# Start times of the first batch's causal convolution in the hand-timed emission schedule

A Trainium2 kernel in Tile, reviewed for correctness before it was run.

## The reference

~~~python
import numpy as np
import jax
import jax.numpy as jnp
def _softmax(x, axis=-1):
    return jax.nn.softmax(x, axis=axis)
def _gelu(x):
    return jax.nn.gelu(x, approximate=True)
def _silu(x):
    return jax.nn.silu(x)
def _sigmoid(x):
    return jax.nn.sigmoid(x)
def _layernorm(x, axis=-1, eps=1e-05):
    m = jnp.mean(x, axis=axis, keepdims=True)
    v = jnp.var(x, axis=axis, keepdims=True)
    return (x - m) / jnp.sqrt(v + eps)
def _scatter_add(tgt, idx, src, axis=0):
    return tgt.at[idx].add(src)
def _segment_sum(src, seg, n):
    return jax.ops.segment_sum(src, seg, n)
kernel_name = 'mk_prb_d1_jaxref_r4_004917'
def setup_inputs(seed: int=0):
    np.random.seed(seed)
    _w = jnp.asarray
    def _L0_attn_setup():
        import jax, jax.numpy as jnp
        from jax import lax
        import numpy as np
        DIM = 256
        HID = 384
        K = 4
        C_CONST = 8.0
        def _hawk_forward(x, Wg, Wi, conv_w, conv_b, lru_Wi, lru_bi, lru_Wg, lru_bg, lam, Wo):
            H = Wg.shape[0]
            k = conv_w.shape[-1]
            gate = jnp.einsum('bsd,hd->bsh', x, Wg)
            u = jnp.einsum('bsd,hd->bsh', x, Wi)
            y = lax.conv_general_dilated(u.transpose(0, 2, 1), conv_w, window_strides=(1,), padding=[(k - 1, 0)], dimension_numbers=('NCH', 'OIH', 'NCH'), feature_group_count=H) + conv_b[None, :, None]
            y = y.transpose(0, 2, 1)
            ig = jax.nn.sigmoid(jnp.einsum('bsh,gh->bsg', y, lru_Wi) + lru_bi)
            rg = jax.nn.sigmoid(jnp.einsum('bsh,gh->bsg', y, lru_Wg) + lru_bg)
            alpha = jnp.exp(-C_CONST * jax.nn.softplus(lam) * rg)
            beta = jnp.sqrt(1.0 - alpha ** 2 + 1e-06)
            xbeta = beta * ig * y
            def combine(c1, c2):
                a1, b1 = c1
                a2, b2 = c2
                return (a1 * a2, a2 * b1 + b2)
            _, h = lax.associative_scan(combine, (alpha, xbeta), axis=1)
            return jnp.einsum('bsh,dh->bsd', jax.nn.gelu(gate, approximate=False) * h, Wo)
        key = jax.random.key(seed)
        ks = jax.random.split(key, 12)
        d, h = (DIM, HID)
        x = jax.random.normal(ks[0], (4, 1024, d), dtype=jnp.float32)
        Wg = jax.random.normal(ks[1], (h, d), dtype=jnp.float32) * d ** (-0.5)
        Wi = jax.random.normal(ks[2], (h, d), dtype=jnp.float32) * d ** (-0.5)
        conv_w = jax.random.normal(ks[3], (h, 1, K), dtype=jnp.float32) * (1.0 / K) ** 0.5
        conv_b = jax.random.normal(ks[4], (h,), dtype=jnp.float32) * 0.02
        lru_Wi = jax.random.normal(ks[5], (h, h), dtype=jnp.float32) * h ** (-0.5)
        lru_bi = jnp.zeros((h,), dtype=jnp.float32)
        lru_Wg = jax.random.normal(ks[6], (h, h), dtype=jnp.float32) * h ** (-0.5)
        lru_bg = jnp.zeros((h,), dtype=jnp.float32)
        lam = jnp.linspace(-4.323, -9.0, h, dtype=jnp.float32)
        Wo = jax.random.normal(ks[7], (d, h), dtype=jnp.float32) * h ** (-0.5)
        return {'x': x, 'Wg': Wg, 'Wi': Wi, 'conv_w': conv_w, 'conv_b': conv_b, 'lru_Wi': lru_Wi, 'lru_bi': lru_bi, 'lru_Wg': lru_Wg, 'lru_bg': lru_bg, 'lam': lam, 'Wo': Wo}
    _L0_attn_in = _L0_attn_setup()
    def _L0_ffn_setup():
        import jax, jax.numpy as jnp
        import numpy as np
        DIM = 256
        def _reference_tuple_inner(x, W_r, W_k, W_v, mu_r, mu_k):
            B, T, C = x.shape
            x_prev = jnp.concatenate([jnp.zeros((B, 1, C), x.dtype), x[:, :-1, :]], axis=1)
            xr = mu_r * x + (1.0 - mu_r) * x_prev
            xk = mu_k * x + (1.0 - mu_k) * x_prev
            r = jax.nn.sigmoid(jnp.einsum('btc,dc->btd', xr, W_r))
            k = jnp.einsum('btc,dc->btd', xk, W_k)
            k_act = jnp.square(jax.nn.relu(k))
            out = r * jnp.einsum('btc,dc->btd', k_act, W_v)
            new_state = x[:, -1, :]
            return (out, new_state)
        key = jax.random.key(seed)
        ks = jax.random.split(key, 6)
        B, T, C = (8, 512, DIM)
        x = jax.random.normal(ks[0], (B, T, C), dtype=jnp.float32)
        s = 1.0 / np.sqrt(C)
        W_r = jax.random.uniform(ks[1], (C, C), jnp.float32, -s, s)
        W_k = jax.random.uniform(ks[2], (C, C), jnp.float32, -s, s)
        W_v = jax.random.uniform(ks[3], (C, C), jnp.float32, -s, s)
        mu_r = jax.random.uniform(ks[4], (C,), jnp.float32)
        mu_k = jax.random.uniform(ks[5], (C,), jnp.float32)
        return {'x': x, 'W_r': W_r, 'W_k': W_k, 'W_v': W_v, 'mu_r': mu_r, 'mu_k': mu_k}
    _L0_ffn_in = _L0_ffn_setup()
    _d = {'L0_attn_x': _L0_attn_in['x'], 'L0_attn_Wg': _L0_attn_in['Wg'], 'L0_attn_Wi': _L0_attn_in['Wi'], 'L0_attn_conv_w': _L0_attn_in['conv_w'], 'L0_attn_conv_b': _L0_attn_in['conv_b'], 'L0_attn_lru_Wi': _L0_attn_in['lru_Wi'], 'L0_attn_lru_bi': _L0_attn_in['lru_bi'], 'L0_attn_lru_Wg': _L0_attn_in['lru_Wg'], 'L0_attn_lru_bg': _L0_attn_in['lru_bg'], 'L0_attn_lam': _L0_attn_in['lam'], 'L0_attn_Wo': _L0_attn_in['Wo'], 'L0_ffn_W_r': _L0_ffn_in['W_r'], 'L0_ffn_W_k': _L0_ffn_in['W_k'], 'L0_ffn_W_v': _L0_ffn_in['W_v'], 'L0_ffn_mu_r': _L0_ffn_in['mu_r'], 'L0_ffn_mu_k': _L0_ffn_in['mu_k']}
    _x0 = _d['L0_attn_x']
    _d['L0_attn_x'] = jax.random.normal(jax.random.fold_in(jax.random.key(seed), 1), (8, 1024, 256), dtype=_x0.dtype)
    del _x0
    return _d
def reference(L0_attn_x, L0_attn_Wg, L0_attn_Wi, L0_attn_conv_w, L0_attn_conv_b, L0_attn_lru_Wi, L0_attn_lru_bi, L0_attn_lru_Wg, L0_attn_lru_bg, L0_attn_lam, L0_attn_Wo, L0_ffn_W_r, L0_ffn_W_k, L0_ffn_W_v, L0_ffn_mu_r, L0_ffn_mu_k):
    def _L0_attn_ref(x, Wg, Wi, conv_w, conv_b, lru_Wi, lru_bi, lru_Wg, lru_bg, lam, Wo):
        import jax, jax.numpy as jnp
        from jax import lax
        import numpy as np
        DIM = 256
        HID = 384
        K = 4
        C_CONST = 8.0
        def _hawk_forward(x, Wg, Wi, conv_w, conv_b, lru_Wi, lru_bi, lru_Wg, lru_bg, lam, Wo):
            H = Wg.shape[0]
            k = conv_w.shape[-1]
            gate = jnp.einsum('bsd,hd->bsh', x, Wg)
            u = jnp.einsum('bsd,hd->bsh', x, Wi)
            y = lax.conv_general_dilated(u.transpose(0, 2, 1), conv_w, window_strides=(1,), padding=[(k - 1, 0)], dimension_numbers=('NCH', 'OIH', 'NCH'), feature_group_count=H) + conv_b[None, :, None]
            y = y.transpose(0, 2, 1)
            ig = jax.nn.sigmoid(jnp.einsum('bsh,gh->bsg', y, lru_Wi) + lru_bi)
            rg = jax.nn.sigmoid(jnp.einsum('bsh,gh->bsg', y, lru_Wg) + lru_bg)
            alpha = jnp.exp(-C_CONST * jax.nn.softplus(lam) * rg)
            beta = jnp.sqrt(1.0 - alpha ** 2 + 1e-06)
            xbeta = beta * ig * y
            def combine(c1, c2):
                a1, b1 = c1
                a2, b2 = c2
                return (a1 * a2, a2 * b1 + b2)
            _, h = lax.associative_scan(combine, (alpha, xbeta), axis=1)
            return jnp.einsum('bsh,dh->bsd', jax.nn.gelu(gate, approximate=False) * h, Wo)
        return _hawk_forward(x, Wg, Wi, conv_w, conv_b, lru_Wi, lru_bi, lru_Wg, lru_bg, lam, Wo)
    def _L0_ffn_ref(x, W_r, W_k, W_v, mu_r, mu_k):
        import jax, jax.numpy as jnp
        import numpy as np
        DIM = 256
        def _reference_tuple_inner(x, W_r, W_k, W_v, mu_r, mu_k):
            B, T, C = x.shape
            x_prev = jnp.concatenate([jnp.zeros((B, 1, C), x.dtype), x[:, :-1, :]], axis=1)
            xr = mu_r * x + (1.0 - mu_r) * x_prev
            xk = mu_k * x + (1.0 - mu_k) * x_prev
            r = jax.nn.sigmoid(jnp.einsum('btc,dc->btd', xr, W_r))
            k = jnp.einsum('btc,dc->btd', xk, W_k)
            k_act = jnp.square(jax.nn.relu(k))
            out = r * jnp.einsum('btc,dc->btd', k_act, W_v)
            new_state = x[:, -1, :]
            return (out, new_state)
        return _reference_tuple_inner(x, W_r, W_k, W_v, mu_r, mu_k)[0]
    x = L0_attn_x
    xn = _layernorm(x, axis=-1)
    x = x + _L0_attn_ref(xn, L0_attn_Wg, L0_attn_Wi, L0_attn_conv_w, L0_attn_conv_b, L0_attn_lru_Wi, L0_attn_lru_bi, L0_attn_lru_Wg, L0_attn_lru_bg, L0_attn_lam, L0_attn_Wo) + _L0_ffn_ref(xn, L0_ffn_W_r, L0_ffn_W_k, L0_ffn_W_v, L0_ffn_mu_r, L0_ffn_mu_k)
    return x
_drawn_inputs = setup_inputs
def setup_inputs(seed=0):
    import zlib
    import numpy as np
    out = dict(_drawn_inputs(seed))
    spreads = {'L0_attn_lru_bi': (0.0, 0.662), 'L0_attn_lru_bg': (0.0, 0.8)}
    factors = {'L0_ffn_W_r': 3.364, 'L0_ffn_mu_r': 6.77}
    for name, (base, spread) in spreads.items():
        noise = np.random.default_rng([zlib.crc32(name.encode()), seed]).standard_normal(out[name].shape)
        drawn = base * np.exp(spread * noise) if base else spread * noise
        out[name] = jnp.asarray(drawn.astype(out[name].dtype))
    for name, factor in factors.items():
        out[name] = (out[name] * factor).astype(out[name].dtype)
    return out
~~~

## The kernel before

This version read memory that it had not written, or went out of bounds:

~~~text
RuntimeError: Attempt to read data for sbuf tensor u_80 (id: 25) accessed memory that's partially uninitialized
~~~

~~~python
from contextlib import ExitStack
import concourse.bass as bass
import concourse.tile as tile
from concourse import mybir
from concourse._compat import with_exitstack
from concourse.masks import make_identity
F32 = mybir.dt.float32
AF = mybir.ActivationFunctionType
ALU = mybir.AluOpType
P = 128
NT = 512
K = 4
LN_EPS = 1e-5
BETA_EPS = 1e-6
HC = 3
DC = 2
COL_CONV_W = 0
COL_CONV_B = COL_CONV_W + K * HC
COL_BI = COL_CONV_B + HC
COL_BG = COL_BI + HC
COL_LAM = COL_BG + HC
COL_MU_R = COL_LAM + HC
COL_MU_K = COL_MU_R + DC
COLS = COL_MU_K + DC
@with_exitstack
def kernel_body(
    ctx: ExitStack,
    tc: tile.TileContext,
    x: bass.AP,
    params: bass.AP,
    w_g: bass.AP,
    w_i: bass.AP,
    lru_wi: bass.AP,
    lru_wg: bass.AP,
    w_o: bass.AP,
    w_r: bass.AP,
    w_k: bass.AP,
    w_v: bass.AP,
    out: bass.AP,
):
    nc = tc.nc
    B, S, D = x.shape
    TT = S // P
    HALVES = [slice(h * NT, (h + 1) * NT) for h in range(2)]
    assert S == 2 * NT
    const = ctx.enter_context(tc.tile_pool(name="const", bufs=1))
    psum = ctx.enter_context(tc.tile_pool(name="psum", bufs=1, space=bass.MemoryType.PSUM))
    def fixed(name, shape, dtype=F32):
        return const.tile([P] + shape, dtype, tag=name, name=name)
    weights, sums = {}, {}
    par = fixed("par", [COLS])
    half_b = fixed("half_b", [2 * HC])
    mu_rest = fixed("mu_rest", [2 * DC])
    ident = fixed("ident", [P])
    ln_eps = fixed("ln_eps", [1])
    beta_eps = fixed("beta_eps", [1])
    xs = [fixed(f"x{n}", [TT, D]) for n in range(2)]
    ress = [fixed(f"res{n}", [TT, D]) for n in range(2)]
    mvs = [fixed(f"mv{n}", [TT, nc.vector.BN_AGGR_DIM]) for n in range(3)]
    st = fixed("st", [TT, nc.vector.BN_STATS_DIM])
    stds = [fixed(f"std{n}", [TT]) for n in range(2)]
    xnT = fixed("xnT", [DC, S + 1])
    mixes = {"k": fixed("xk", [DC, S]), "r": fixed("xr", [DC, S])}
    u = fixed("u", [HC, S + K - 1])
    y = fixed("y", [HC, S])
    gs = [fixed(f"g{n}", [HC, S]) for n in range(2)]
    tr, ti, q = fixed("tr", [HC, S]), fixed("ti", [HC, S]), fixed("q", [HC, S])
    xsum = fixed("xsum", [4, NT])
    ysum = fixed("ysum", [4, NT])
    tf = xsum.rearrange("p a b -> p (a b)").rearrange("p (t d) -> p t d", d=D)
    def key_home(s):
        home = ysum.rearrange("p a b -> p (a b)") if s < B - 1 else xs[0].rearrange("p t d -> p (t d)")
        return home.rearrange("p (c s) -> p c s", s=S)
    fives = [fixed(f"five{n}", [NT]) for n in range(3)]
    banks = [psum.tile([P, NT], F32, tag=f"bank{n}", name=f"bank{n}") for n in range(8)]
    warm = fives[0].bitcast(mybir.dt.bfloat16)[:, 0:NT]
    free = list(range(8))
    five_next = [0]
    def take():
        return free.pop(0)
    def give(b):
        free.append(b)
    def column(c):
        return par[:, c : c + 1]
    def load_weight(engine, name, src):
        weights[name] = fixed(f"w_{name}", list(src.shape)[1:])
        engine.dma_start(weights[name], src)
    def decay_rate():
        lam = par[:, COL_LAM : COL_LAM + HC]
        e, z, z2, s, sp, rate = (fixed(f"sp_{n}", [HC]) for n in ("e", "z", "z2", "s", "sp", "rate"))
        nc.scalar.activation(e, lam, AF.Abs)
        nc.scalar.activation(e, e, AF.Exp, scale=-1.0)
        nc.vector.tensor_scalar(z, e, 2.0, None, ALU.add)
        nc.vector.reciprocal(z, z)
        nc.vector.tensor_tensor(z, z, e, ALU.mult)
        nc.vector.tensor_tensor(z2, z, z, ALU.mult)
        nc.vector.tensor_scalar(s, z2, 1.0 / 19.0, None, ALU.mult)
        for n in range(17, 1, -2):
            nc.vector.scalar_tensor_tensor(s, s, 1.0 / n, z2, ALU.add, ALU.mult)
        nc.vector.scalar_tensor_tensor(s, s, 1.0, z, ALU.add, ALU.mult)
        nc.vector.tensor_scalar(sp, lam, 0.0, None, ALU.max)
        nc.vector.scalar_tensor_tensor(sp, s, 2.0, sp, ALU.mult, ALU.add)
        nc.vector.tensor_scalar(rate, sp, -4.0, None, ALU.mult)
        return rate
    U_GROUPS = [(("i", 0), ("i", 1)), (("i", 2), ("g", 0)), (("g", 1), ("g", 2))]
    L_GROUPS = [(("lg", 0), ("lg", 1)), (("lg", 2), ("li", 0)), (("li", 1), ("li", 2))]
    def block(row, c):
        w, m = row
        return weights[w][:, c, m * P : (m + 1) * P]
    def weight_sums(engine, group):
        top, low = group
        s = fixed(f"s_{top[0]}{top[1]}", [4, P])
        engine.tensor_tensor(s[:, 0, :], block(low, 0), block(low, 1), ALU.add)
        engine.tensor_tensor(s[:, 2, :], block(top, 0), block(low, 0), ALU.subtract)
        engine.tensor_tensor(s[:, 1, :], s[:, 0, :], block(top, 0), ALU.subtract)
        engine.tensor_tensor(s[:, 3, :], block(top, 1), s[:, 1, :], ALU.subtract)
        sums[group] = s
    def token_sums(dst, b11, b12, b21, b22, pair=None):
        nc.gpsimd.tensor_tensor(dst[:, 0, :], b12, b11, ALU.subtract)
        nc.gpsimd.tensor_tensor(dst[:, 2, :], b22, dst[:, 0, :], ALU.subtract)
        nc.gpsimd.tensor_tensor(dst[:, 1, :], b22, b12, ALU.subtract)
        nc.gpsimd.tensor_tensor(dst[:, 3, :], b21, dst[:, 2, :], ALU.subtract)
    def product(b, lhsT, rhs, start=False):
        nc.tensor.matmul(banks[b], lhsT, rhs, start=start, stop=True, skip_group_check=True)
    steps = []
    clock = [0.0]
    end_of = {}
    def at(t, f, *args):
        steps.append((t, len(steps), f, args))
    def pe(name, length, f, *args):
        at(clock[0], f, *args)
        clock[0] += length
        end_of[name] = clock[0]
    def now():
        return clock[0]
    class Group:
        def __init__(self, name, group, chunk, tsum, out, third=None):
            self.name, self.group, self.chunk, self.tsum = name, group, chunk, tsum
            self.out, self.third = out, third
            self.bank = {}
        def step(self, n):
            top, low = self.group
            S, T, chunk, third = sums.get(self.group), self.tsum, self.chunk, self.third
            bank = self.bank
            extra = 1 if third else 0
            def s1():
                bank["A"], bank["C"] = take(), take()
                product(bank["A"], block(top, 0), chunk(0, 0), start=True)
                product(bank["C"], sums[self.group][:, 0, :], T[:, 0, :], start=True)
            def seed():
                bank["B"] = take()
                nc.scalar.copy(banks[bank["B"]], banks[bank["A"]])
            def five():
                self.five = fives[five_next[0] % 3]
                five_next[0] += 1
                nc.scalar.copy(self.five, banks[bank["C"]])
            def s2():
                product(bank["A"], block(top, 1), chunk(1, 0))
                if third:
                    product(bank["A"], block(top, 2), third(0))
                product(bank["B"], sums[self.group][:, 1, :], T[:, 2, :])
            def fork_c():
                nc.vector.tensor_tensor(banks[bank["C"]], banks[bank["B"]], self.five, ALU.add)
            def s3():
                product(bank["B"], sums[self.group][:, 2, :], T[:, 1, :])
                product(bank["C"], sums[self.group][:, 3, :], chunk(1, 1))
                if third:
                    product(bank["C"], block(top, 2), third(1))
            def fork_d():
                if third:
                    bank["D"] = take()
                    d = banks[bank["D"]]
                else:
                    d = self.out(1, 1, None)
                nc.vector.tensor_tensor(d, banks[bank["B"]], self.five, ALU.add)
            def s4():
                product(bank["B"], block(low, 1), T[:, 3, :])
                if third:
                    product(bank["B"], block(low, 2), third(0))
            def s5():
                product(bank["D"], block(low, 2), third(1))
            def evict(key, r, h):
                self.out(r, h, banks[bank[key]])
                give(bank[key])
            t = now()
            if n == 1:
                pe(f"{self.name}.1", 2, s1)
                at(t + 1.1, seed)
                at(t + 2.1, five)
            elif n == 2:
                pe(f"{self.name}.2", 2 + extra, s2)
                at(t + 1.1 + extra, evict, "A", 0, 0)
                at(now() + 0.1, fork_c)
                self.after_c = now() + 0.1
            elif n == 3:
                assert t > self.after_c
                pe(f"{self.name}.3", 2 + extra, s3)
                at(t + 1.1, fork_d)
                self.after_d = t + 1.1
                at(now() + 0.1, evict, "C", 0, 1)
                if not third:
                    at(t + 2.0, self.out, 1, 1, "sbuf")
            elif n == 4:
                assert t > self.after_d
                pe(f"{self.name}.4", 1 + extra, s4)
                at(now() + 0.1, evict, "B", 1, 0)
            else:
                assert t > self.after_d
                pe(f"{self.name}.5", 1, s5)
                at(now() + 0.1, evict, "D", 1, 1)
    def u_out(s):
        g = gs[s % 2]
        def place(gi, r, h, src):
            w, m = U_GROUPS[gi][r]
            if w == "i":
                dst = u[:, m, K - 1 + h * NT : K - 1 + (h + 1) * NT]
                if src is None:
                    return dst
                if not isinstance(src, str):
                    nc.scalar.copy(dst, src)
            else:
                dst = g[:, m, HALVES[h]]
                if src is None:
                    return dst
                nc.scalar.activation(dst, dst if isinstance(src, str) else src, AF.Gelu)
        return place
    def l_out(gi, r, h, src):
        w, m = L_GROUPS[gi][r]
        dst, b = (tr, HC) if w == "lg" else (ti, 0)
        nc.scalar.activation(
            dst[:, m, HALVES[h]], src, AF.Tanh, bias=half_b[:, b + m : b + m + 1], scale=0.5
        )
    def u_group(s, gi):
        place = u_out(s)
        return Group(
            f"u{gi}_{s}",
            U_GROUPS[gi],
            lambda c, h: xnT[:, c, 1 + h * NT : 1 + (h + 1) * NT],
            xsum,
            lambda r, h, src: place(gi, r, h, src),
        )
    def l_group(s, gi):
        return Group(
            f"l{gi}_{s}",
            L_GROUPS[gi],
            lambda c, h: y[:, c, HALVES[h]],
            ysum,
            lambda r, h, src: l_out(gi, r, h, src),
            third=lambda h: y[:, 2, HALVES[h]],
        )
    def load(s, t, n):
        nc.sync.dma_start(
            xs[s % 2][:, t : t + n, :],
            x[s, t * P : (t + n) * P, :].rearrange("(t p) d -> p t d", p=P),
        )
    def load_again(s):
        nc.sync.dma_start(ress[s % 2], x[s].rearrange("(t p) d -> p t d", p=P))
    def stats(s, t, n):
        for a in range(t, t + n):
            nc.vector.bn_stats(st[:, a, :], xs[s % 2][:, a, :])
        for a in range(t, t + n):
            nc.vector.bn_aggr(mvs[s % 3][:, a, :], st[:, a, :])
    def deviation(s, t=0, n=TT):
        nc.scalar.activation(
            stds[s % 2][:, t : t + n], mvs[s % 3][:, t : t + n, 1], AF.Sqrt, bias=ln_eps
        )
    def inverse(s, t, n):
        r, m = stds[s % 2][:, t : t + n], mvs[s % 3][:, t : t + n, 0]
        nc.vector.reciprocal(r, r)
        nc.vector.scalar_tensor_tensor(m, m, -1.0, r, ALU.mult, ALU.mult)
    def normalize(s, t, n, engine=None):
        for a in range(t, t + n):
            xa = xs[s % 2][:, a, :]
            r, m = stds[s % 2][:, a : a + 1], mvs[s % 3][:, a, 0:1]
            if engine is nc.vector:
                nc.vector.tensor_scalar(xa, xa, r, m, ALU.mult, ALU.add)
            else:
                nc.scalar.activation(xa, xa, AF.Identity, bias=m, scale=r)
    def transposes(s, c, h):
        b = take()
        for t in range(4):
            nc.tensor.matmul(
                banks[b][:, t * P : (t + 1) * P],
                xs[s % 2][:, 4 * h + t, c * P : (c + 1) * P],
                ident,
                is_transpose=True,
                start=(t == 0),
                stop=True,
                skip_group_check=True,
            )
        tbank[s, c, h] = b
    tbank = {}
    def put_transposed(s, c, h):
        b = tbank.pop((s, c, h))
        nc.scalar.copy(xnT[:, c, 1 + h * NT : 1 + (h + 1) * NT], banks[b])
        give(b)
    def x_sums():
        def half(c, h):
            return xnT[:, c, 1 + h * NT : 1 + (h + 1) * NT]
        token_sums(xsum, half(0, 0), half(0, 1), half(1, 0), half(1, 1))
    def y_sums():
        def half(c, h):
            return y[:, c, HALVES[h]]
        token_sums(ysum, half(0, 0), half(0, 1), half(1, 0), half(1, 1))
    MU = {"k": COL_MU_K, "r": COL_MU_R}
    def mix_before(which, c):
        n = MU[which] - COL_MU_R + c
        nc.scalar.activation(
            mixes[which][:, c, :], xnT[:, c, 0:S], AF.Copy, scale=mu_rest[:, n : n + 1]
        )
    def mix(which, c):
        dst = mixes[which][:, c, :]
        nc.vector.scalar_tensor_tensor(
            dst, xnT[:, c, 1 : S + 1], column(MU[which] + c), dst, ALU.mult, ALU.add
        )
    def key(m, h):
        b = take()
        for c in range(DC):
            product(b, block(("k", m), c), mixes["k"][:, c, HALVES[h]], start=(c == 0))
        kbank[m, h] = b
    kbank = {}
    def key_relu(s, m, h):
        ka = key_home(s)
        b = kbank.pop((m, h))
        nc.scalar.activation(ka[:, m, HALVES[h]], banks[b], AF.Relu)
        give(b)
    def key_square(s, h):
        ka = key_home(s)
        nc.scalar.activation(ka[:, :, HALVES[h]], ka[:, :, HALVES[h]], AF.Square)
    def by_token(w, lhs, t, chunks):
        b = take()
        for j in range(2):
            for c in range(chunks):
                nc.tensor.matmul(
                    banks[b][:, j * D : (j + 1) * D],
                    lhs[:, c, (t + j) * P : (t + j + 1) * P],
                    weights[w][:, c, :],
                    start=(j == 0 and c == 0),
                    stop=True,
                    skip_group_check=True,
                )
        return b
    token_bank = {}
    def two_tiles(b):
        return banks[b].rearrange("p (j d) -> p j d", j=2)
    def r_product(t):
        token_bank["r", t] = by_token("r", mixes["r"], t, DC)
    def r_tanh(t):
        b = token_bank.pop(("r", t))
        nc.scalar.activation(tf[:, t : t + 2, :], two_tiles(b), AF.Tanh, scale=0.5)
        give(b)
    def v_product(s, t):
        token_bank["v", t] = by_token("v", key_home(s), t, DC)
    def value(t):
        b = token_bank.pop(("v", t))
        o = tf[:, t : t + 2, :]
        nc.vector.scalar_tensor_tensor(o, o, 1.0, two_tiles(b), ALU.add, ALU.mult)
        give(b)
    def add_value(s, h):
        o = ress[s % 2][:, 4 * h : 4 * h + 4, :]
        nc.vector.scalar_tensor_tensor(o, tf[:, 4 * h : 4 * h + 4, :], 0.5, o, ALU.mult, ALU.add)
    def o_product(s, t):
        token_bank["o", t] = by_token("o", gs[s % 2], t, HC)
    def add_hawk(s, t, pieces=1):
        b = token_bank.pop(("o", t))
        n = 2 // pieces
        for j in range(0, 2, n):
            o = ress[s % 2][:, t + j : t + j + n, :]
            nc.vector.tensor_tensor(o, o, two_tiles(b)[:, j : j + n, :], ALU.add)
            rows = out_rows(s, t + j, n)
            nc.sync.dma_start(rows, o)
        give(b)
    def out_rows(s, t, n):
        return out[s, t * P : (t + n) * P, :].rearrange("(t p) d -> p t d", p=P)
    def conv_first(m):
        nc.scalar.activation(
            y[:, m, :],
            u[:, m, 0:S],
            AF.Identity,
            bias=column(COL_CONV_B + m),
            scale=column(COL_CONV_W + m),
        )
    def conv_rest(m, k):
        nc.vector.scalar_tensor_tensor(
            y[:, m, :],
            u[:, m, k : k + S],
            column(COL_CONV_W + k * HC + m),
            y[:, m, :],
            ALU.mult,
            ALU.add,
        )
    def decay(m):
        r = rate[:, m : m + 1]
        nc.scalar.activation(tr[:, m, :], tr[:, m, :], AF.Exp, bias=r, scale=r)
    def decay_square(m):
        nc.scalar.activation(q[:, m, :], tr[:, m, :], AF.Square)
    def decay_rest(m):
        nc.vector.tensor_scalar(q[:, m, :], q[:, m, :], -1.0, 1.0, ALU.mult, ALU.add)
    def beta(m):
        nc.scalar.activation(q[:, m, :], q[:, m, :], AF.Sqrt, bias=beta_eps)
    def gated_input(m, p=slice(0, S)):
        nc.vector.scalar_tensor_tensor(ti[:, m, p], ti[:, m, p], 1.0, y[:, m, p], ALU.add, ALU.mult)
    def scaled_input(m, p=slice(0, S)):
        nc.vector.scalar_tensor_tensor(ti[:, m, p], ti[:, m, p], 0.5, q[:, m, p], ALU.mult, ALU.mult)
    def recur(m, p=slice(0, S)):
        before = 0.0 if p.start == 0 else q[:, m, p.start - 1 : p.start]
        nc.vector.tensor_tensor_scan(q[:, m, p], tr[:, m, p], ti[:, m, p], before, ALU.mult, ALU.add)
    def gated_state(s, m, p=slice(0, S)):
        g = gs[s % 2]
        nc.vector.tensor_tensor(g[:, m, p], g[:, m, p], q[:, m, p], ALU.mult)
    def tp(s):
        for h in range(2):
            for c in range(DC):
                pe(f"t{c}{h}_{s}", 0.5, transposes, s, c, h)
                at(now() + 0.1, put_transposed, s, c, h)
    def keys(s, h, m):
        pe(f"k{m}{h}_{s}", 2, key, m, h)
        at(now() + 0.1, key_relu, s, m, h)
        if m == 1:
            at(now() + 0.7, key_square, s, h)
    def gates(s, t):
        pe(f"r{t}_{s}", 2, r_product, t)
        at(now() + 0.1, r_tanh, t)
    def values(s, t):
        pe(f"v{t}_{s}", 2, v_product, s, t)
        at(now() + 0.1, value, t)
        if t % 4 == 2:
            at(now() + 0.6, add_value, s, t // 4)
    def outs(s, t, pieces=1):
        pe(f"o{t}_{s}", 3, o_product, s, t)
        at(now() + 0.1, add_hawk, s, t, pieces)
    def mixing(act, dve):
        for n, (which, c) in enumerate((w, c) for w in "kr" for c in range(DC)):
            at(act + 1.3 * n, mix_before, which, c)
            at(dve + 1.6 * n, mix, which, c)
    def chain(s, b):
        if s + 2 < B:
            at(b + 7.2, deviation, s + 2)
            at(b + 26, inverse, s + 2, 0, TT)
        for m in range(HC):
            at(b + [7.3, 8.5, 10.5][m], beta, m)
            at(b + [0.5, 1.7, 7.5][m], gated_input, m)
            at(b + [9, 13, 17.5][m], scaled_input, m)
            for h in range(2):
                at(b + [10.3, 14.4, 19][m] + 1.5 * h, recur, m, HALVES[h])
            at(b + [23, 24.5, 26][m], gated_state, s, m)
    def convolution(act, dve):
        for m in range(HC):
            at(act + 3 * m, conv_first, m)
            for k in range(1, K):
                at(dve + 4.5 * m + 1.5 * (k - 1), conv_rest, m, k)
    def decays(b):
        for m in range(HC):
            at(b + [0.3, 0.4, 3.4][m], decay, m)
            at(b + [4, 5.2, 6.2][m], decay_square, m)
            at(b + [5.5, 6.5, 9][m], decay_rest, m)
    with tc.manual_schedule():
        nc.vector.memset(warm, 0.0)
        nc.gpsimd.memset(ln_eps, LN_EPS)
        nc.gpsimd.memset(beta_eps, BETA_EPS)
        make_identity(nc, ident)
        for t in range(0, TT, 2):
            load(0, t, 2)
            if t == 2:
                load_weight(nc.scalar, "i", w_i)
                nc.scalar.dma_start(par, params)
                nc.scalar.preload_act_table(AF.Sqrt)
        load_weight(nc.sync, "g", w_g)
        load_weight(nc.sync, "k", w_k)
        load_weight(nc.sync, "r", w_r)
        load_weight(nc.sync, "lg", lru_wg)
        load_weight(nc.sync, "li", lru_wi)
        load(1, 0, TT)
        load_weight(nc.sync, "v", w_v)
        load_weight(nc.sync, "o", w_o)
        nc.gpsimd.memset(xnT[:, :, 0:1], 0.0)
        nc.gpsimd.memset(u[:, :, 0 : K - 1], 0.0)
        for n in range(16):
            nc.tensor.matmul(banks[n % 8], warm[:, 0:P], warm, start=True, stop=True)
        for t in range(0, TT, 2):
            stats(0, t, 2)
            deviation(0, t, 2)
            inverse(0, t, 2)
            normalize(0, t, 1, nc.vector)
            normalize(0, t + 1, 1)
        for g in U_GROUPS:
            weight_sums(nc.gpsimd, g)
        clock[0] = -3.0
        tp(0)
        at(-0.5, x_sums)
        nc.vector.tensor_scalar(half_b, par[:, COL_BI : COL_BG + HC], 0.5, None, ALU.mult)
        nc.vector.tensor_scalar(
            mu_rest, par[:, COL_MU_R : COL_MU_K + DC], -1.0, 1.0, ALU.mult, ALU.add
        )
        mixing(1.0, 4.5)
        clock[0] = 0.0
        rate = None
        lgs = {}
        for s in range(B):
            b = now()
            first, last = s == 0, s == B - 1
            us = [u_group(s, n) for n in range(3)]
            ls = [l_group(s, n) for n in range(3)]
            before = lgs.get(s - 1)
            us[0].step(1)
            if before:
                before.step(4)
            us[0].step(2)
            if before:
                before.step(5)
                chain(s - 1, b)
            us[1].step(1)
            keys(s, 0, 0)
            us[0].step(3)
            us[1].step(2)
            keys(s, 0, 1)
            us[0].step(4)
            us[2].step(1)
            us[1].step(3)
            keys(s, 1, 0)
            us[2].step(2)
            us[1].step(4)
            keys(s, 1, 1)
            us[2].step(3)
            gates(s, 0)
            gates(s, 2)
            us[2].step(4)
            at(b + 30, load_again, s)
            convolution(b + (12 if first else 22), b + (15.2 if first else 28))
            if first:
                at(b + 24, stats, 1, 0, TT)
                at(b + 30, deviation, 1)
                at(b + 31, inverse, 1, 0, TT)
            if not last:
                for t in range(TT):
                    at(b + (35 if first else 41) + t, normalize, s + 1, t, 1)
                gates(s, 4)
                gates(s, 6)
                for t in range(0, TT, 2):
                    values(s, t)
                at(now() - 0.1, y_sums)
                if not first:
                    outs(s - 1, 0)
                    outs(s - 1, 2)
                ls[0].step(1)
                if not first:
                    outs(s - 1, 4)
                ls[0].step(2)
                ls[1].step(1)
                tp(s + 1)
                if s + 2 < B:
                    if first:
                        at(b + 10, load, s + 2, 0, TT)
                    if s + 3 < B:
                        at(now() + 1, load, s + 3, 0, TT)
                    at(now() + 14, stats, s + 2, 0, 4)
                    at(now() + 18, stats, s + 2, 4, 4)
                at(now() + 1.5, x_sums)
                mixing(now() + 2, now() + 5)
                ls[0].step(3)
                if not first:
                    outs(s - 1, 6)
                ls[0].step(4)
                ls[1].step(2)
                ls[0].step(5)
                decays(now())
                ls[2].step(1)
                ls[1].step(3)
                ls[2].step(2)
                ls[1].step(4)
                ls[1].step(5)
                ls[2].step(3)
                lgs[s] = ls[2]
            else:
                for t in range(0, TT, 2):
                    outs(s - 1, t)
                at(now() - 6, y_sums)
                ls[0].step(1)
                gates(s, 4)
                ls[0].step(2)
                ls[1].step(1)
                ls[0].step(3)
                ls[1].step(2)
                ls[0].step(4)
                ls[2].step(1)
                ls[0].step(5)
                ls[1].step(3)
                decays(now())
                ls[2].step(2)
                ls[1].step(4)
                ls[1].step(5)
                ls[2].step(3)
                gates(s, 6)
                ls[2].step(4)
                ls[2].step(5)
                e = now()
                at(e - 7, gated_input, 0)
                for m in range(HC):
                    at(e + [0.3, 1, 2][m], beta, m)
                    if m:
                        at(e + 0.3 + m / 10, gated_input, m, slice(0, NT))
                for h in range(2):
                    for m in range(HC):
                        if m and h:
                            at(e + 5 + m, gated_input, m, slice(NT, S))
                        at(e + 1 + 4 * h + m, scaled_input, m, HALVES[h])
                        at(e + 1.1 + 4 * h + m, recur, m, HALVES[h])
                        at(e + 1.2 + 4 * h + m, gated_state, s, m, HALVES[h])
                for t in range(0, TT, 2):
                    values(s, t)
                for t in range(0, TT, 2):
                    outs(s, t, 2)
        def constants():
            nonlocal rate
            rate = decay_rate()
        at(31.0, constants)
        for n, g in enumerate(L_GROUPS):
            at(20.0 + n, weight_sums, nc.gpsimd, g)
        for _, _, f, args in sorted(steps, key=lambda e: e[:2]):
            f(*args)
_OUTS = [((8, 1024, 256), "float32")]
def kernel(**inputs):
    import numpy as _np
    import concourse.bacc as _bacc
    import concourse.tile as _tile
    from concourse import mybir as _mybir
    from concourse.bass_utils import run_bass_kernel_spmd as _run
    given = {k: _np.asarray(v) for k, v in inputs.items()}
    def transposed(w):
        w = w.T
        return _np.ascontiguousarray(w.reshape(-1, P, w.shape[1]).transpose(1, 0, 2))
    def columns(v):
        return v.reshape(-1, P).T
    attn = {k[len("L0_attn_") :]: v for k, v in given.items() if k.startswith("L0_attn_")}
    ffn = {k[len("L0_ffn_") :]: v for k, v in given.items() if k.startswith("L0_ffn_")}
    params = _np.concatenate(
        [columns(attn["conv_w"][:, 0, k]) for k in range(K)]
        + [columns(attn[n]) for n in ("conv_b", "lru_bi", "lru_bg", "lam")]
        + [columns(ffn[n]) for n in ("mu_r", "mu_k")],
        axis=1,
    )
    laid = {
        "x": attn["x"],
        "params": params,
        "w_g": transposed(attn["Wg"]),
        "w_i": transposed(attn["Wi"]),
        "lru_wi": transposed(attn["lru_Wi"]),
        "lru_wg": transposed(attn["lru_Wg"]),
        "w_o": transposed(attn["Wo"]),
        "w_r": transposed(ffn["W_r"]),
        "w_k": transposed(ffn["W_k"]),
        "w_v": transposed(ffn["W_v"]),
    }
    nc = _bacc.Bacc("TRN2", target_bir_lowering=False, num_devices=1)
    arrays, args = {}, []
    for name, a in laid.items():
        a = _np.ascontiguousarray(a)
        arrays[f"in_{name}_dram"] = a
        args.append(nc.dram_tensor(f"in_{name}_dram", a.shape, _mybir.dt.from_np(a.dtype), kind="ExternalInput").ap())
    for i, (shape, dtype) in enumerate(_OUTS):
        dt = _mybir.dt.from_np(_np.dtype(dtype))
        args.append(nc.dram_tensor(f"out_{i}_dram", shape, dt, kind="ExternalOutput").ap())
    with _tile.TileContext(nc) as tc:
        kernel_body(tc, *args)
    r = _run(nc, [arrays], core_ids=[0])
    got = tuple(r.results[0][f"out_{i}_dram"] for i in range(len(_OUTS)))
    return got[0]
~~~

## The change

The kernel fuses layernorm, a gated linear-recurrence block and a channel-mix block. It emits its instructions in the order of hand-assigned times, so that the engines overlap. The change gives the first batch's convolution later slots, 15 for the ScalarE tap and 18 for the VectorE taps, so that all rows of `u` have been evicted before they are read. Later batches keep their offsets, and the arithmetic is unchanged.

~~~diff
--- before.py
+++ after.py
@@ -525,9 +525,9 @@
             gates(s, 0)
             gates(s, 2)
             us[2].step(4)
             at(b + 30, load_again, s)
-            convolution(b + (12 if first else 22), b + (15.2 if first else 28))
+            convolution(b + (15 if first else 22), b + (18 if first else 28))
             if first:
                 at(b + 24, stats, 1, 0, TT)
                 at(b + 30, deviation, 1)
                 at(b + 31, inverse, 1, 0, TT)
~~~

## The check

The check is the build for the chip, then a run in the instruction-level simulator with its race detector on. The run must end, and the outputs must be finite and agree with the reference within bounds. The ways it can end:

A. it passes
B. a data race: two accesses to the same memory (SBUF, PSUM or DRAM) that nothing orders, a PSUM bank conflict among them
C. a semaphore race: a wait that different increments can meet, or an increment or clear that is not ordered with a wait and can change what the wait sees
D. deadlock or hang: instructions wait on each other for ever, whether the build finds the cycle, the simulator stops, or the run times out
E. NaN or inf turns up in an output or on the way
F. wrong values: finite, but they differ from the reference by more than the check allows
G. a read of memory that was never written or still holds another tile's data, or an access out of bounds
H. the build refuses the kernel: no space, an operand or instruction that the hardware rules do not allow, or a check of the builder such as low-precision accumulation
I. the chip stops the program with an error

## The review, before the run

Closures run in order of time, `sorted(steps, key=lambda e: e[:2])`. Dependencies follow that emission order. A read emitted before its write therefore gets no wait and sees whatever is there. Every read's time has to be compared with its write's time.

**The changed lines, batch 0 (b = 0).** PE slots:
- `us[0]` steps 1 to 4 start at 0, 2, 8 and 14.
- `us[1]` steps 1 to 4 start at 4, 10, 17 and 23.

Writes to `u`:
- Row 0: A at 3.1, C at 10.1.
- Row 1: `fork_d` at 9.1, B at 15.1.
- Row 2: A at 11.1, C at 19.1.

`conv_first` now runs at 15, 18 and 21, each after the writes to its own row. The old times 12, 15 and 18 missed 15.1 and 19.1, which explains the reported error. `conv_rest` runs from 18 to 30, and each row follows its `conv_first`. Columns 0 to 2 of `u` are memset, and the last tap ends at column S+K-1. This fault is closed.

**Checked and safe**
- `y` is complete at 30; `y_sums` is at 44.9 and `ls[0].step(1)` at 45.
- `ysum` doubles as the key home. Its last reader, `v_product` for t=6, is emitted at 43, before `y_sums`.
- `tf` shares `xsum`. `r_tanh` overwrites slices 0 to 3 at 30.1, 32.1, 35.1 and 37.1. Their last matmul reads are at 15, 26, 21 and 32.
- `xs[0]` is reloaded at 10, after its transposes. `xs[1]` is reloaded at 55, after its last transpose at 53.5.
- The `take`/`give` sequence does not change, because convolution uses no bank. The earlier version built and reached the simulator, so space, asserts and operand rules hold.
- Later batches' convolution at b+22 and b+28 follows its `u` writes (row 1 finishes at b+18.1, row 2 at b+22.1).

**Least trusted place: `decays(now())` in the non-last branch.** The clock after `values` is 45. From there:
- `ls[0].1` 45–47, `ls[0].2` 47–50, `ls[1].1` 50–52, `tp(1)` 52–54.
- `ls[0].3` 54–57, `ls[0].4` 57–59, `ls[1].2` 59–62, `ls[0].5` 62–63.

So `decays` gets b = 63. Its offsets `[0.3, 0.4, 3.4]` put `decay(2)` at 66.4.

Row 2 of `tr` comes from `ls[1]`, whose top row is `("lg", 2)`. Half 0 is A, evicted at 61.1. Half 1 is C, evicted by `at(now() + 0.1, evict, "C", 0, 1)` in `ls[1].step(3)`. But `ls[2].step(1)` stands between, taking 63–65. Step 3 therefore runs 65–68, and C is evicted at 68.1.

`decay(2)` reads all of `tr[:, m, :]` at 66.4, which is 1.7 units before `tr[:, 2, 512:1024]` gets its first write. `tr` is a single fixed tile with no alias, and nothing memsets it. Both instructions are on ScalarE, whose queue is strict FIFO by the Trainium skill's PSUM page, so the early read cannot slip behind the Tanh. In batch 0 that half holds bytes never written, and the simulator should refuse the read as it did for `u`. In the last branch, `decays` follows `ls[1].step(3)`, so there the order is right.

**A second, quieter fault.** `mixing(1.0, 4.5)` puts `mix("k", 1)` at 6.1. `keys(0, 0, 0)` issues its matmuls at 6.0. For c=1 they read only the `mix_before` part, which is initialised but incomplete. The keys of output channels 0–127 for tokens 0–511 of batch 0 would come out finite and wrong. That would show only in the final comparison, after the `tr` read has stopped the run.

**Numerics and synchronisation.** The code writes no semaphores by hand, and waits follow emission order, so races and hangs look unlikely.

Chances: A 3%, B 1%, C 1%, D 1%, E 3%, F 8%, G 81%, H 1%, I 1%.

Forecast: G

## The result

The version read memory that it had not written, or went out of bounds.

~~~text
RuntimeError: Attempt to read data for sbuf tensor tr_84 (id: 29) accessed memory that's partially uninitialized
~~~

## The repair

A later version passed the same check. Against the failing version:

~~~diff
--- before.py
+++ after.py
@@ -451,9 +451,9 @@
                 at(dve + 4.5 * m + 1.5 * (k - 1), conv_rest, m, k)
     def decays(b):
         for m in range(HC):
-            at(b + [0.3, 0.4, 3.4][m], decay, m)
-            at(b + [4, 5.2, 6.2][m], decay_square, m)
-            at(b + [5.5, 6.5, 9][m], decay_rest, m)
+            at(b + [0.3, 0.4, 5.3][m], decay, m)
+            at(b + [3, 4, 6.5][m], decay_square, m)
+            at(b + [5, 6, 9][m], decay_rest, m)
     with tc.manual_schedule():
         nc.vector.memset(warm, 0.0)
         nc.gpsimd.memset(ln_eps, LN_EPS)
~~~

## Why

The fault is in lines that the change did not touch. `decays(b)` places `decay(2)` at `b + 3.4`. That call reads and rewrites all 1024 columns of `tr[:, 2, :]` with `AF.Exp`.

Row 2 of `tr` comes from `ls[1]`, whose top row is `("lg", 2)`. Columns 0–511 are evicted in its step 2. Columns 512–1023 are evicted in its step 3, by `at(now() + 0.1, evict, "C", 0, 1)`. The non-last branch runs:

- `decays(now())`
- `ls[2].step(1)`, two units
- `ls[1].step(3)`, three units because of the third chunk

The eviction therefore lands at `b + 5.1`, 1.7 units after the read.

For batch 0 the clock counts out as follows. The `values` calls end at 45, and `ls[0].step(5)` ends at 63, so b = 63. `evict("A", 0, 0)` of `ls[1]` is at 61.1, `decay(2)` at 66.4 and the C eviction at 68.1. Closures are emitted in time order, so the Exp comes before the Tanh that fills the second half. `tr` is a fixed tile with no memset, so half of that operand was never written. The simulator reports `tr_84` as "partially uninitialized".

The change itself worked. The first batch's convolution moved to 15 and 18, and the error moved from `u_80` to `tr_84`. The `decays` lines are the same in both versions, so the `tr` fault was already there. The earlier version stopped first, on a read of `u` placed at 15.

The line that repairs it is `at(b + [0.3, 0.4, 5.3][m], decay, m)`. At `b + 5.3`, which is 68.3 in batch 0, `decay(2)` follows the eviction at `b + 5.1`. The Exp then works on finished Tanh values in both halves.

This is a cure and not a way to quiet the checker. In the old order the Tanh at `b + 5.1` would overwrite the Exp result in columns 512–1023. `decay_square` at `b + 6.2` and the later scan would then take raw Tanh values as the decay factor there. The relative times are the same in every non-last batch, so batches 0 to 6 would all be affected. From the second batch on the half holds old data, and a check for unwritten memory has nothing to report there.

The other two edited lines have nothing to do with the fault. `decay_square(2)` at the old 6.2 already follows 5.3. Rows 0 and 1 were complete in time, since the last of them, bank D of `ls[0]`, is evicted at 63.1 and `decay(1)` is at 63.4. Those lines shift ScalarE and VectorE work around the moved call. Moving only 3.4 to 5.3 should be enough (not run).

One point is left. `mix("k", 1)` in batch 0 is at 6.1, and the first `key` that reads it is at 6.0. The passing version leaves both lines unchanged. Those keys are therefore wrong there, but within the bounds.

## On a chip

It would do harm on a chip, as wrong values with no error: columns 512–1023 of `tr` row 2 would keep Tanh outputs where decay factors belong, in batches 0 to 6. This rests on the emission order in the code and on the Trainium skill's PSUM page, which says that ScalarE's queue is strict FIFO; nothing was run on a chip.

## The review in hindsight

The review named the fault, the tile and the letter. The deciding step was to leave the changed lines once they checked out and to lay other readers of fixed tiles against their last writers: "`decay(2)` reads all of `tr[:, m, :]` at 66.4, which is 1.7 units before `tr[:, 2, 512:1024]` gets its first write." It counted `ls[2].step(1)` between `decays(now())` and `ls[1].step(3)`, and that is where the offset 3.4 falls short. It also saw that the last branch has the safe order.

There is one real flaw. On the `mix` order it said the wrong keys "would show only in the final comparison". The repaired version keeps `mixing(1.0, 4.5)` and the key slot at 6.0, and it passed that comparison. The order of 6.0 and 6.1 is in the code. The size of the resulting error was never estimated against the check's bounds before it was said to show there.

The review also worked out the harm for batch 0 alone. The same offsets hold in every non-last batch, and in the later ones the result would be silently wrong instead of refused.

## What to carry to other kernels

Where instructions are emitted in hand-assigned times, compare each reader's time with the last write to every part of what it reads, counting the lengths of the steps queued in between. An uninitialised-read error names the read that stopped the run, and others may lie behind it, so after moving one reader, recheck the others that use fixed offsets. Look hardest at the first trip for refused reads, and at later trips for the same order hidden by old data in the tile.
